# A change to a kernel

A Trainium2 kernel in raw Bass. Each change is traced through the code before it is run; then its result is given, and at the end why.

## The inputs

From the reference program:

~~~python
kernel_name = 'mk_gnn_preln_d4_gnn_r16_704b61'
~~~

The reference program's inputs, by name, type and shape:

~~~text
x: float32 [512, 512]
src: int32 [16384]
dst: int32 [16384]
edge_type_2: int32 [16384]
edge_weight: float32 [16384]
node_vec1: float32 [512, 1]
L0_gnn_W_gcn: float32 [2, 512, 512]
L0_gnn_b_gcn: float32 [2, 512]
L0_gnn_W_mlp: float32 [2, 512, 512]
L0_gnn_b_mlp: float32 [2, 512]
L1_gnn_f_w1: float32 [64, 16]
L1_gnn_f_b1: float32 [16]
L1_gnn_f_w2: float32 [16, 16]
L1_gnn_f_b2: float32 [16]
L1_gnn_s1_w: float32 [4, 16, 512]
L1_gnn_s1_b: float32 [4, 512]
L1_gnn_b1_w: float32 [4, 16, 512]
L1_gnn_b1_b: float32 [4, 512]
L1_gnn_wq: float32 [4, 512, 512]
L1_gnn_bq: float32 [4, 512]
L1_gnn_wk: float32 [4, 512, 512]
L1_gnn_bk: float32 [4, 512]
L1_gnn_wv: float32 [4, 512, 512]
L1_gnn_bv: float32 [4, 512]
L1_gnn_wo: float32 [4, 512, 512]
L1_gnn_bo: float32 [4, 512]
L1_gnn_s2_w: float32 [4, 16, 512]
L1_gnn_s2_b: float32 [4, 512]
L1_gnn_b2_w: float32 [4, 16, 512]
L1_gnn_b2_b: float32 [4, 512]
L1_gnn_m_w1: float32 [4, 512, 512]
L1_gnn_m_b1: float32 [4, 512]
L1_gnn_m_w2: float32 [4, 512, 512]
L1_gnn_m_b2: float32 [4, 512]
L2_gnn_W: float32 [512, 512]
L2_gnn_b: float32 [512]
L2_gnn_diffusion_weights: float32 [4]
L3_gnn_basis1: float32 [30, 512, 512]
L3_gnn_att1: float32 [2, 30]
L3_gnn_gate_w1: float32 [2, 512, 1]
L3_gnn_root1: float32 [512, 512]
L3_gnn_bias1: float32 [512]
L3_gnn_basis2: float32 [30, 512, 512]
L3_gnn_att2: float32 [2, 30]
L3_gnn_gate_w2: float32 [2, 512, 1]
L3_gnn_root2: float32 [512, 512]
L3_gnn_bias2: float32 [512]
~~~

## The kernel

This version passes the check below. Parts that the changes do not touch are left out, as marked.

~~~python
from contextlib import ExitStack
import concourse.bass as bass
from concourse import mybir
ALU = mybir.AluOpType
ACT = mybir.ActivationFunctionType
AX = mybir.AxisListType
F32 = mybir.dt.float32
F32R = mybir.dt.float32r
I32 = mybir.dt.int32
I16 = mybir.dt.int16
U8 = mybir.dt.uint8
P = 128
NODES = 512
D = 512
NT = NODES // P
# ... lines 16 to 33 left out
HEADS = 4
DH = D // HEADS
BLOCKS = 4
FREQS = 32
PERIOD = 16
COND = 16
BASES = 30
QUADS = 4
STRIPS = 4
STRIP = P // STRIPS
GROUPS = 4
ROWS_IN_GROUP = STRIPS
RUN = GROUPS * ROWS_IN_GROUP
SET_ROWS = QUADS * RUN
LAYER_SETS = D // SET_ROWS
SETS = 2 * LAYER_SETS
BLOCK_SETS = 2
EARLY_SETS = 6
PASS_GROUPS = NODES // P * GROUPS
QSLOTS = 3
WINDOW = GROUPS - 1 + STRIP
STEPS = 3
RING = 7
EPS = 1e-5
SCALE = DH ** -0.5
NOEDGE = -1e30
MAGIC = 1.5 * 2 ** 23
TURN = 6.283185
class Tiles:
    def __init__(self, names, base, banks=None):
        self.at = {n: j for j, n in enumerate(names)}
        self.base, self.n, self.banks = base, len(names), banks
        self.end = base + len(names)
    def bank(self, name):
        return self.banks[name] if self.banks else self.at[name] % RING
def l1_order():
    ln = lambda s, t: [("S" + s, t), ("B" + s, t)]
    scores = lambda h: [("s", h, j) for j in range(NT)]
    PT = lambda h: [("PT", h, m) for m in range(NT)]
    o = ln("a", 0) + ln("a", 1) + [("Ta", 0)] + ln("a", 2) + [("Ta", 1), ("v", 0)] + ln("a", 3)
    o += [("Ta", 2), ("v", 1), ("Ta", 3)]
    o += [("q", 0), ("k", 0), ("v", 2)] + scores(0) + [("q", 1), ("k", 1)]
    for h in range(1, HEADS):
        o += PT(h - 1) + ([("v", 3)] if h == 1 else []) + scores(h) + [("PV", h - 1)]
        if h + 1 < HEADS:
            o += [("q", h + 1), ("k", h + 1)]
    o += PT(HEADS - 1) + [("PV", HEADS - 1)]
    o += [("o", 0), ("o", 1)] + ln("b", 0) + ln("b", 1) + [("o", 2), ("Tb", 0), ("Tb", 1)] + ln("b", 2)
    o += [("o", 3)] + ln("b", 3) + [("Tb", 2), ("Tb", 3)]
    o += [("M", m) for m in range(KT)] + [("X", t) for t in range(NT)]
    return o
def program(nc, x_d, src_d, dst_d, type_d, w_d, noise_d, l0, l1, l2, l3, out_d, mix_d, ct_d, x_s):
    top = ExitStack()
    with top:
        def sb(name, shape, dt=F32, ctx=top):
            return ctx.enter_context(nc.sbuf_tensor(name, shape, dt))
# ... lines 90 to 103 stand in the diff
        n3 = Tiles([("T", t) for t in range(4)]
                   + [n for l in range(2) for n in [("g", l)] + [("Z", l, r, t) for r in range(2) for t in range(4)]
                      + [("R", l, t) for t in range(4)]], n2.end)
        def highs(names, base):
            return {n: base + j for j, n in enumerate(names)}, base + len(names)
        hi0, e = highs([n for n in n0.at if n[0] in ("T", "V", "Y", "G", "U") or n[:2] == ("H", 0)], 0)
        HI1 = e
        names1 = [n for n in order1 if n[0] in ("Ta", "v", "q", "k", "PT", "PV", "Tb", "M")]
        hi1 = {n: j for j, n in enumerate(names1)}
        PERH = len(names1)
        hi2, e = highs([n for n in n2.at if n[0] == "T" or n[1] < STEPS], HI1 + BLOCKS * PERH)
        hi3, e = highs([n for n in n3.at if n[0] in ("T", "Z") or (n[0] == "R" and n[1] == 0)], e)
        x = sb("x", [P, NT, D])
        mask = sb("mask", [P, NT, NODES])
        xn0 = mask
        adj = sb("adj", [P, NT, NODES], U8)
        ident = sb("ident", [P, P])
        ones = sb("ones", [P, P])
        sel = sb("sel", [P, 7, P], F32R)
        stk = sb("stk", [P, NODES], F32R)
# ... lines 124 to 132 left out
        mv = sb("mv", [P, NT, 2])
        ve = sb("ve", [P, NT])
        rstd = sb("rstd", [P, NT])
        pace = sb("pace", [P, 64])
        nmean = sb("nmean", [P, NT])
# ... lines 138 to 228 left out
        hv = sb("hv", [P, 2, D], ctx=ec)
        slope = sb("slope", [P, 2, D], ctx=ec)
        ln_c = sb("ln_c", [P, NT, NODES], ctx=ec)
# ... lines 232 to 235 left out
        xl = sb("xl", [P, NT, D], ctx=c1)
# ... lines 237 to 273 left out
        ring = top.enter_context(nc.psum_tensor("ring", [P, RING, 512], F32))
# ... lines 275 to 286 left out
        tile_taken = sem("tile_taken")
# ... lines 288 to 303 left out
        ct_stored = sem("ct_stored")
# ... lines 305 to 318 left out
        cnt_act = sem("cnt_act")
# ... lines 320 to 328 left out
        ln_rstd = sem("ln_rstd")
        ln_xn = sem("ln_xn")
# ... lines 331 to 334 left out
        xl_ready = sem("xl_ready")
# ... lines 336 to 360 left out
        def last_use(w):
            if w < W1:
                return n0.base + n0.at[(("V", 3), ("Y", 3), ("U", 3), ("H", 1, 3))[w]]
            if w < W2:
                i, j = divmod(w - W1, 6)
                return n1.base + i * PER + n1.at[(("v", "q", "k", "o", "M", "X")[j], 3)]
# ... lines 367 to 381 left out
        def set_rows(t):
            if isinstance(t, int) and t < LAYER_SETS:
                return 0, t * SET_ROWS
            return 1, (t - LAYER_SETS) * SET_ROWS
        def quad_place(t, k):
            if isinstance(t, int) and t < EARLY_SETS:
# ... lines 388 to 391 left out
        def pass_quad(k):
            held = mask if k == QSLOTS else quad[:, k, :, :]
            return held[0:QUADS * BASES, :, :]
        @block.sync
        def _(sp):
# ... lines 397 to 420 left out
            vecs = [l0["b_mlp"][0:1], l0["b_gcn"][1:2], l0["b_mlp"][1:2]]
            vecs += [b.rearrange("(a d) -> a d", a=1) for b in (l2["b"], l3["bias"][0], l3["bias"][1])]
            for j, v in zip((0, 2, 3, 4, 5, 6), vecs):
# ... lines 424 to 431 left out
            assert n_small[0] == SMALL
            def load_cond(b, n, ready):
                if ready is not None:
# ... lines 435 to 443 left out
            def load_group(t, k):
                if not isinstance(t, int) or t >= EARLY_SETS:
# ... lines 446 to 479 left out
            for r in range(2):
                sp.dma_start(ct_d[r], CT[r][:]).then_inc(ct_stored, 16)
# ... lines 482 to 486 left out
            sp.wait_ge(tile_taken, n0.end)
            sp.dma_start(rows(x_s), x[:]).then_inc(x_stored, 16)
            def block_loads(i, nxt, last):
# ... lines 490 to 502 left out
                if last:
                    sp.wait_ge(tile_taken, n1.base + i * PER + n1.at[("PT", HEADS - 1, NT - 1)] + 1)
# ... lines 505 to 514 left out
            sp.wait_ge(tile_taken, n2.base)
# ... lines 516 to 523 left out
            for t in range(NT):
                sp.wait_ge(tile_taken, n3.base + n3.at[("R", 1, t)] + 1)
# ... lines 526 to 528 left out
        def _(pool):
# ... lines 530 to 535 left out
            for clear in (ident, ones, half, zero_l):
                v = clear[:].bitcast(F32) if clear is zero_l else clear[:]
                last = g.memset(v, 1.0 if clear is ones else -0.5 if clear is half else 0.0)
# ... lines 539 to 562 left out
            for l in range(2):
                for r in range(2):
                    c = slice(0, WINDOW - STRIP // 2) if r == 0 else slice(WINDOW - STRIP // 2, WINDOW)
                    last = g.tensor_scalar(att_shift[0:QUADS * BASES, l, c], iota[0:QUADS * BASES, c], place[0:QUADS * BASES, r:r + 1],
                                           att[0:QUADS * BASES, l, r:r + 1], ALU.is_equal, ALU.mult)
# ... lines 568 to 591 left out
            def inverse_root(n, t):
                pool.wait_ge(ln_var, n + 1)
                g.tensor_tensor(rstd[:, t:t + 1], ve[:, t:t + 1], half[:, 0:1], ALU.pow).then_inc(ln_rstd, 1)
            pool.wait_ge(const_ready, 3)
            pool.wait_ge(ln_var, NT)
            g.tensor_tensor(rstd[:], ve[:], half[:], ALU.pow).then_inc(ln_rstd, NT)
            pool.wait_ge(ln_rstd, NT)
            g.tensor_tensor(nmean[:], mv[:, :, 0], rstd[:], ALU.mult).then_inc(mean_step, 1)
            pool.wait_ge(mean_step, 1)
            g.tensor_scalar(nmean[:], nmean[:], -1.0, None, ALU.mult).then_inc(ln_xn, NT)
            pool.wait_ge(marks_made, 1)
            low_weight(0, slot(0))
            low_weight(1, slot(1))
            pool.wait_ge(deg_step, 1)
            g.tensor_tensor(dg[:, 2, :], dg[:, 1, :], half[:], ALU.pow).then_inc(deg_pool, 1)
            low_weight(2, slot(2))
            for j in range(NT):
                pool.wait_ge(tile_taken, n0.base + n0.at[("C", j)] + 1)
                g.tensor_scalar(both[:, j, :], both[:, j, :], 1.0, None, ALU.min).then_inc(adj_step, 1)
                pool.wait_ge(adj_step, 2 * j + 1)
                d = both[:, j, j * P:(j + 1) * P]
# ... lines 613 to 621 stand in the diff
                for t in range(NT):
                    inverse_root(i * 8 + (12 + t), t)
                for j in (5, 6):
                    low_weight(i * 6 + (W1 + j), j % 3)
                for t in range(NT):
                    inverse_root(i * 8 + (16 + t), t)
            with pool.Fori(0, BLOCKS) as i:
                block_lows(i)
            for t in range(NT):
                inverse_root(44 + t, t)
            for w in (W3, W3 + 1):
                low_weight(w, slot(w))
            for t in range(NT):
                inverse_root(48 + t, t)
            for w in range(W3 + 2, W3 + 6):
                low_weight(w, slot(w))
        @block.scalar
        def _(act):
            a = nc.scalar
            def load_weight(s, source, freed=None):
                if freed is not None:
# ... lines 643 to 658 left out
            def bank(T, name):
                return ring[:, T.bank(name), :]
            def high(T, base, name, out, func=ACT.Copy, **kw):
                act.wait_ge(tile_ready, base + (T.at[name] + 1))
                src = bank(T, name)
# ... lines 664 to 676 left out
            act.wait_ge(tile_ready, pre.base + pre.at["tab"] + 1)
            a.activation(vals[:, :, 1].bitcast(F32R), ring[:, pre.bank("tab"), 3 * P:4 * P], ACT.Copy).then_inc(whi_ready, 1)
# ... lines 679 to 683 left out
            def distance(s, n, e, count):
                act.wait_ge(onehot_used, n + 1)
                a.activation(ohs[:, s, :], iota[:], ACT.Abs, bias=minus_srcT[:, e]).then_inc(distance_ready, count)
            def same_source(s, n, count):
                act.wait_ge(distance_ready, n + 1)
                a.activation(ohs[:, s, :], ohs[:, s, :].bitcast(F32), ACT.Relu, bias=1.0, scale=-1.0).then_inc(src_ready, count)
# ... lines 690 to 737 left out
            act.wait_ge(ln_xn, NT)
            for t in range(NT):
                a.activation(xn0[:, t, :], x[:, t, :], ACT.Relu, bias=nmean[:, t:t + 1], scale=rstd[:, t:t + 1]).then_inc(h0_hi, 1)
# ... lines 741 to 745 left out
            for t in range(NT):
                high(n0, n0.base, ("T", t), hb_h[0][:, :, t * P:(t + 1) * P])
            hw(1)
            act.wait_ge(emb_step, 4)
            a.activation(rnd[:], noise[:], ACT.Sin, scale=TURN).then_inc(emb_act, 1)
            hw(2)
            for m in range(KT):
                high(n0, n0.base, ("V", m), hb_h[1][:, m, :])
            lw(3)
            act.wait_ge(tile_taken, n0.base + n0.at["z1"] + 1)
            a.activation(sil[0][:], sil[1][:], ACT.Exp, scale=-1.0).then_inc(emb_act, 1)
            for m in range(NT):
                act.wait_ge(deg_step, 7 + m)
                a.activation(An_h[:, m, :], Araw[:, m, :], ACT.Copy).then_inc(deg_act, 1)
            take_set(NT)
            for t in range(NT):
                high(n0, n0.base, ("Y", t), hb_h[0][:, t, :])
            lw(4)
            def log_counts(j):
                act.wait_ge(cnt_step, 2 * j + 2)
                a.activation(ln_c[:, j, :], ln_c[:, j, :], ACT.Ln).then_inc(cnt_act, 1)
            def leak(l, t):
                act.wait_ge(tile_ready, n0.base + n0.at[("H", l, t)] + 1)
# ... lines 769 to 774 stand in the diff
                a.activation(hb_h[1][:, t, :], hv[:, t % 2, :], ACT.Copy).then_inc(hi_ready, 1)
            for m in range(KT):
                high(n0, n0.base, ("G", m), hb_h[0][:, m, :])
            hw(3)
            log_counts(0)
            log_counts(1)
            for m in range(KT):
                high(n0, n0.base, ("U", m), hb_h[1][:, m, :])
                if m + 2 < NT:
                    log_counts(m + 2)
            lw(5)
# ... lines 786 to 794 stand in the diff
                    high(n1, b, name, out, func)
                def hwi(j):
                    high_weight(j % 3, i * 2 + (W1 + j) // 3)
                def lwi(j, freed):
                    source = weight_source(W1 + 6 * i + j) if last else block_weight(i + j // 6, j % 6)
                    load_weight(j % 3, source, freed)
                def after(name):
                    return b + (n1.at[name] + 1)
                def exps(h):
                    pr = probs_of[h % 2]
                    for j in range(NT):
                        act.wait_ge(tile_taken, after(("s", h, j)))
                        a.activation(pr[:, j, :], pr[:, j, :], ACT.Exp, bias=nmin[:, h % 2, j:j + 1], scale=-1.0,
                                     accum_out=rsum[:, h % 2, j:j + 1]).then_inc(exp_ready, 1)
                def norm_rows(s, t):
                    hi(("T" + s, t), yT_h[:, :, t * P:(t + 1) * P])
                def value(t):
                    hi(("v", t), vm_h[:, t, :])
                def query(h):
                    hi(("q", h), qk_h[:, 0, :])
# ... lines 815 to 824 left out
                def scale_probs(h):
                    act.wait_ge(rden_ready, i * (2 * HEADS) + (2 * h + 2))
                    pr = probs_of[h % 2]
                    for j in range(NT):
                        a.activation(pr[:, j, :], pr[:, j, :], ACT.Copy, scale=rden[:, h % 2, j:j + 1]).then_inc(probs_ready, 1)
# ... lines 830 to 870 left out
                for m in range(KT):
                    hi(("M", m), vm_h[:, m, :], ACT.Relu)
# ... lines 873 to 881 left out
            for t in range(NT):
                high(n2, n2.base, ("T", t), y2T_h[:, :, t * P:(t + 1) * P])
# ... lines 884 to 887 left out
            for k in range(1, STEPS):
                hw(W3 + k - 1)
                for t in range(NT):
                    high(n2, n2.base, ("A", k, t), cur_h[:, k % 2, t, :], ACT.Identity, scale=rinv[:, t:t + 1])
# ... lines 892 to 897 left out
            for t in range(NT):
                high(n3, n3.base, ("T", t), hT_h[0][:, :, t * P:(t + 1) * P])
            for l in range(2):
                act.wait_ge(tile_ready, n3.base + n3.at[("g", l)] + 1)
                a.activation(ge[:], ring[:, n3.bank(("g", l)), 0:2 * NT], ACT.Exp, scale=-1.0).then_inc(gate_exp, 1)
                act.wait_ge(gate_step, l + 1)
                for r in range(2):
                    for t in range(NT):
                        high(n3, n3.base, ("Z", l, r, t), Z_h[:, r, t, :], ACT.Identity,
                             scale=gate[:, 2 * t + r:2 * t + r + 1])
                    if l == 0:
                        lw(W3 + 3 + r)
                if l == 0:
                    hw(W3 + 3)
                    for m in range(KT):
                        high(n3, n3.base, ("R", 0, m), hT_h[1][:, m, :], ACT.Relu)
# ... lines 914 to 918 left out
        def _(dve):
# ... lines 920 to 922 left out
            def bank(T, name):
                return ring[:, T.bank(name), :]
            def ready(T, base, name):
                dve.wait_ge(tile_ready, base + (T.at[name] + 1))
            def taken(T, base, name):
                dve.wait_ge(tile_taken, base + (T.at[name] + 1))
            def low(T, base, name, hi_count, out, hi, func=None, scalar=None):
                dve.wait_ge(hi_ready, hi_count + 1)
                src = bank(T, name)
                if len(out.shape) == 3:
                    src = src.rearrange("p (a b) -> p a b", a=out.shape[1])
                if func is None:
                    v.tensor_tensor(out, src, f(hi), ALU.subtract).then_inc(tile_taken, 1)
                else:
                    v.scalar_tensor_tensor(out, src, scalar, f(hi), func, ALU.subtract).then_inc(tile_taken, 1)
# ... lines 938 to 941 left out
            def norm_stats(src, t, n):
                v.bn_stats(stats[:, t, :], src).then_inc(ln_stats, 1)
                dve.wait_ge(ln_stats, n + 1)
                hold()
                v.bn_aggr(mv[:, t, :], stats[:, t, :]).then_inc(ln_mv, 1)
                dve.wait_ge(ln_mv, n + 1)
                v.tensor_scalar(ve[:, t:t + 1], mv[:, t, 1:2], EPS, None, ALU.add).then_inc(ln_var, 1)
            def normalise(out, src, t, n):
                dve.wait_ge(ln_rstd, n + 1)
                v.tensor_scalar(out, src, mv[:, t, 0:1], rstd[:, t:t + 1], ALU.subtract, ALU.mult).then_inc(ln_xn, 1)
# ... lines 952 to 955 left out
            v.tensor_scalar(turn_f[:], turn_no[:], 1.0, None, ALU.mult)
# ... lines 957 to 960 left out
            for r in range(2):
                last = v.tensor_scalar(place[:, r:r + 1], quadno[:], float(GROUPS), float(GROUPS - 1 + r * (STRIP // 2) - CENTRE), ALU.mult, ALU.add)
            last.then_inc(att_step, 1)
            dve.wait_ge(table_ready, 1)
            v.scalar_tensor_tensor(turn_of[:, 2, :], turn_of[:, 0, :], BODY - 1.0, turn_of[:, 1, :], ALU.is_le, ALU.mult
# ... lines 966 to 976 left out
            v.tensor_tensor(turn_hit[:], tile_hit[:].unsqueeze(2).broadcast_to([P, HALVES, TURNS]),
                            turn_of[:, 2, :].unsqueeze(1).broadcast_to([P, HALVES, TURNS]), ALU.mult).then_inc(table_ready, 1)
            v.tensor_copy(half_hit[:], tile_hit[:].unsqueeze(2).broadcast_to([P, HALVES, TURNS])).then_inc(table_ready, 1)
            dve.wait_ge(whi_ready, 1)
            ready(pre, pre.base, "tab")
            tab = bank(pre, "tab")
            v.tensor_scalar(minus_srcT[:], tab[:, 0:P], -1.0, float(CENTRE), ALU.mult, ALU.add)
# ... lines 984 to 986 left out
            v.tensor_tensor(vals[:, :, 3], tab[:, 3 * P:4 * P], vals[:, :, 1], ALU.subtract).then_inc(tile_taken, 1)
            ready(pre, pre.base, "flag")
            hits = bank(pre, "flag")
            v.scalar_tensor_tensor(unit_none[:], hits[:, 4:8:2], 0.0, last_turn[:].broadcast_to([P, 2]), ALU.is_equal, ALU.mult
                                   ).then_inc(unit_step, 1)
            dve.wait_ge(unit_step, 3)
            v.scalar_tensor_tensor(unit_hit[:, 1:3], hits[:, 0:4:2], 1.0, unit_none[:], ALU.min, ALU.max).then_inc(tile_taken, 1)
            ready(pre, pre.base, "rank")
            rank = bank(pre, "rank")
            v.tensor_scalar(unit_rank[:], rank[:, 0:2], float(CENTRE + 1), None, ALU.subtract).then_inc(unit_step, 1)
            v.scalar_tensor_tensor(unit_first[:], rank[:, 2:4], 1.0, first_code[:], ALU.is_equal, ALU.mult).then_inc(tile_taken, 1)
            dve.wait_ge(unit_step, 4)
            for c in range(2):
                v.tensor_scalar(unit_at[:, c, :], iota[:, 0:UNITS], unit_rank[:, c:c + 1], f(unit_hit[:, c + 1:c + 2]), ALU.is_equal, ALU.mult)
                if c == 0:
                    taken(pre, pre.base, "rank")
                    v.tensor_scalar(unit_code[:], unit_first[:], turn_f[:], None, ALU.add).then_inc(unit_step, 1)
            dve.wait_ge(unit_step, 5)
            v.tensor_tensor(unit_codes[:], unit_code[:].unsqueeze(2).broadcast_to([P, 2, WORD]),
                            unit_scale[:].unsqueeze(1).broadcast_to([P, 2, WORD]), ALU.mult).then_inc(unit_step, 1)
            ready(pre, pre.base, "words")
            v.tensor_copy(words[:], bank(pre, "words")[0:1, 0:WORDS + 1]).then_inc(tile_taken, 1)
            dve.wait_ge(tile_taken, pre.end)
            dve.drain().then_inc(flags_ready, 1)
            def selectors():
                v.tensor_scalar(selv[:, 1, :, :], selv[:, 0, :, :], 0.0, None, ALU.is_ge).then_inc(sel_step, 1)
                dve.wait_ge(sel_step, 1)
                v.scalar_tensor_tensor(sel[:].rearrange("p a b -> p (a b)"), selv[:, 0, :, :].rearrange("p a b -> p (a b)"), 1.0,
                                       selv[:, 1, :, :].rearrange("p a b -> p (a b)"), ALU.is_le, ALU.mult).then_inc(sel_step, 1)
                v.tensor_scalar(rowno[:], rowno[:], 1, None, ALU.bitwise_and).then_inc(sel_step, 1)
                dve.wait_ge(sel_step, 3)
                v.tensor_scalar(minus_odd[:], rowno[:], -1.0, None, ALU.mult).then_inc(sel_step, 1)
                ready(n0, n0.base, "vecs")
                gates = bank(n0, "vecs")[:, 0:4 * KT].rearrange("p (l r k) -> p l k r", l=2, r=2)
                bias = bank(n0, "vecs")[:, 4 * KT:5 * KT].unsqueeze(2).broadcast_to([P, KT, 2])
                v.tensor_copy(gwh[:], gates).then_inc(sel_step, 1)
                v.tensor_copy(bgh[:], bias).then_inc(sel_step, 1)
                dve.wait_ge(sel_step, 6)
                v.tensor_tensor(gwl[:], gates, f(gwh[:]), ALU.subtract).then_inc(sel_step, 1)
                v.tensor_tensor(bgl[:], bias, f(bgh[:]), ALU.subtract).then_inc(tile_taken, 1)
                taken(n0, n0.base, "vecs")
                dve.drain().then_inc(sel_step, 1)
            def bias_of_rows():
                ready(n0, n0.base, "c0")
                v.tensor_tensor(bias_raw[0:2, :], bias_raw[0:2, :], bank(n0, "c0")[0:2, :], ALU.add).then_inc(tile_taken, 1)
                taken(n0, n0.base, "c0")
                v.tensor_copy(bias_rows[:], bias_raw[:]).then_inc(sel_step, 1)
                dve.wait_ge(sel_step, 9)
                v.scalar_tensor_tensor(bias_rows[:], f(bias_rows[:]), minus_odd[:], bias_raw[:], ALU.mult, ALU.add).then_inc(sel_step, 1)
            def angles():
                dve.wait_ge(const_ready, 3)
                dve.wait_ge(small_loaded, 16 * SMALL)
                v.tensor_scalar(noise[:], noise[:], freq[:], 1.0 / PERIOD, ALU.mult, ALU.mult).then_inc(emb_step, 1)
                dve.wait_ge(emb_step, 1)
                v.tensor_scalar(noise[:], noise[:], quarter[:], None, ALU.add).then_inc(emb_step, 1)
                dve.wait_ge(emb_step, 2)
                v.tensor_scalar(rnd[:], noise[:], MAGIC, MAGIC, ALU.add, ALU.subtract).then_inc(emb_step, 1)
                dve.wait_ge(emb_step, 3)
                v.tensor_tensor(noise[:], noise[:], rnd[:], ALU.subtract).then_inc(emb_step, 1)
            def silu_argument():
                ready(n0, n0.base, "z1")
                v.tensor_scalar(sil[1][:], bank(n0, "z1")[0:COND, :], fb1[:], None, ALU.add).then_inc(tile_taken, 1)
            def silu():
                dve.wait_ge(emb_act, 2)
                v.tensor_scalar(sil[0][:], sil[0][:], 1.0, None, ALU.add).then_inc(emb_step, 1)
# ... lines 1052 to 1054 left out
                v.tensor_tensor(sil[0][:], sil[0][:], sil[1][:], ALU.mult).then_inc(emb_step, 1)
            def stack_conditioning():
                xn_c = selv[:, 0, 0:NT, :].rearrange("p a b -> p (a b)")
                ready(n0, n0.base, "z2")
                v.tensor_scalar(xn_c, bank(n0, "z2"), cb[:], None, ALU.add).then_inc(tile_taken, 1)
                taken(n0, n0.base, "z2")
                v.tensor_copy(stk[:], xn_c).then_inc(emb_step, 1)
                dve.wait_ge(emb_step, 8)
                v.scalar_tensor_tensor(stk[:], f(stk[:]), minus_low[:], xn_c, ALU.mult, ALU.add).then_inc(emb_step, 1)
            def split_cond(n, count):
# ... lines 1065 to 1067 left out
                v.scalar_tensor_tensor(cond[:, 2 * n:2 * n + 2, :], f(cond[:, 2 * n:2 * n + 2, :]), minus_loww[:], craw[:],
                                       ALU.mult, ALU.add).then_inc(cond_ready, 1)
# ... lines 1070 to 1073 left out
            def destination(half, s, e):
                at = iota[:, bass.ds(half * HALF, HALF)]
                out = ohd[:, s, :, :].rearrange("p a (b d) -> p (a b) d", b=2)
                return v.scalar_tensor_tensor(out, at.unsqueeze(1).broadcast_to([P, 4, HALF]), dstT[:, e],
                                              vals[:, e, :].rearrange("p a b -> p (a b)").unsqueeze(2).broadcast_to([P, 4, HALF]),
                                              ALU.is_equal, ALU.mult)
            def evict(m, r, done):
# ... lines 1081 to 1083 left out
                v.tensor_tensor(Araw[c, m, :], ring[HALF:P, 2 * r + 1:2 * r + 2, :], Araw[c, m, :], ALU.add).then_inc(half_dve, 1)
# ... lines 1085 to 1122 left out
            for t in range(NT):
                dve.wait_ge(ln_stats, t + 1)
                v.bn_aggr(mv[:, t, :], stats[:, t, :]).then_inc(ln_mv, 1)
            dve.wait_ge(ln_mv, NT)
            v.tensor_scalar(ve[:], mv[:, :, 1], EPS, None, ALU.add).then_inc(ln_var, NT)
# ... lines 1128 to 1143 left out
            for t in range(NT):
                c = slice(t * P, (t + 1) * P)
                low_of(("T", t), hb_l[0][:, :, c], hb_h[0][:, :, c])
            angles()
            selectors()
            ready(n0, n0.base, "deg")
            v.tensor_copy(dg[:, 0, :], bank(n0, "deg")[:, 0:2 * NT:2]).then_inc(tile_taken, 1)
            taken(n0, n0.base, "deg")
            v.tensor_scalar(dg[:, 1, :], dg[:, 0, :], 1e-37, None, ALU.max).then_inc(deg_step, 1)
            dve.wait_ge(deg_pool, 1)
            v.scalar_tensor_tensor(dg[:, 3, :], dg[:, 0, :], 0.0, dg[:, 2, :], ALU.is_gt, ALU.mult).then_inc(deg_step, 1)
            dve.wait_ge(deg_step, 2)
            for j in range(NT):
                v.tensor_scalar(diag[:, j, :], ident[:], dg[:, 3, j:j + 1], None, ALU.mult).then_inc(deg_step, 1)
            for m in range(KT):
                low_of(("V", m), hb_l[1][:, m, :], hb_h[1][:, m, :])
            ready(n0, n0.base, "dinv")
            v.tensor_copy(D2[:], bank(n0, "dinv")).then_inc(tile_taken, 1)
            taken(n0, n0.base, "dinv")
            for m in range(NT):
                v.scalar_tensor_tensor(Araw[:, m, :], Araw[:, m, :], dg[:, 3, m:m + 1], D2[:], ALU.mult, ALU.mult).then_inc(deg_step, 1)
            silu_argument()
            bias_of_rows()
            for m in range(NT):
                dve.wait_ge(deg_act, m + 1)
                v.tensor_tensor(An_l[:, m, :], Araw[:, m, :], f(An_h[:, m, :]), ALU.subtract).then_inc(deg_step, 1)
            for t in range(2):
                low_of(("Y", t), hb_l[0][:, t, :], hb_h[0][:, t, :])
            silu()
            for t in range(2, NT):
                low_of(("Y", t), hb_l[0][:, t, :], hb_h[0][:, t, :])
            stack_conditioning()
            def counts(j):
                ready(n0, n0.base, ("C", j))
                C = bank(n0, ("C", j))
                v.tensor_scalar(mask[:, j, :], C, 0.0, NOEDGE, ALU.is_equal, ALU.mult).then_inc(cnt_step, 1)
# ... lines 1180 to 1191 stand in the diff
                dve.wait_ge(leaky_ready, 4 * l + t + 1)
            for t in range(NT):
                leaky(0, t)
                dve.wait_ge(hi_ready, hi0[("H", 0, t)] + 1)
                v.tensor_tensor(hb_l[1][:, t, :], hv[:, t % 2, :], f(hb_h[1][:, t, :]), ALU.subtract).then_inc(tile_taken, 1)
                v.tensor_tensor(CT[0][:, t, :], Csum[:, t, :], CT[1][:, t, :], ALU.subtract).then_inc(ct_ready, 1)
            split_cond(0, 0)
            for m in range(KT):
                low_of(("G", m), hb_l[0][:, m, :], hb_h[0][:, m, :])
            dve.wait_ge(emb_step, 9)
            counts(0)
            counts(1)
            for m in range(KT):
                low_of(("U", m), hb_l[1][:, m, :], hb_h[1][:, m, :])
                if m + 2 < NT:
# ... lines 1207 to 1231 stand in the diff
                def lo(name, out, hi, **kw):
                    low(n1, b, name, hb + hi1[name], out, hi, **kw)
                def stats_of(n, name, t):
                    taken(n1, b, (name, t))
                    norm_stats(xl[:, t, :], t, n)
                def conditioned(s, t):
                    n = i * 8 + (8 + 4 * "ab".index(s) + t)
                    dve.wait_ge(ln_mv, n + 1)
                    ready(n1, b, ("S" + s, t))
                    v.scalar_tensor_tensor(yp[:, t, :], xl[:, t, :], mv[:, t, 0:1], bank(n1, ("S" + s, t)), ALU.subtract,
                                           ALU.mult).then_inc(tile_taken, 1)
                    dve.wait_ge(ln_rstd, n + 1)
                    taken(n1, b, ("S" + s, t))
                    ready(n1, b, ("B" + s, t))
                    v.scalar_tensor_tensor(yp[:, t, :], yp[:, t, :], rstd[:, t:t + 1], bank(n1, ("B" + s, t)), ALU.mult,
                                           ALU.add).then_inc(tile_taken, 1)
                def transposed(s, t):
                    c = slice(t * P, (t + 1) * P)
                    lo(("T" + s, t), yT_l[:, :, c], yT_h[:, :, c])
                def value(t):
                    lo(("v", t), vm_l[:, t, :], vm_h[:, t, :])
                def residual(name, t):
                    ready(n1, b, (name, t))
                    v.tensor_tensor(xl[:, t, :], xl[:, t, :], bank(n1, (name, t)), ALU.add).then_inc(tile_taken, 1)
                def masked(h):
                    if h == 1:
                        dve.wait_ge(x_stored, 16)
                    for j in range(NT):
                        ready(n1, b, ("s", h, j))
                        hold()
                        v.tensor_tensor_reduce(out=probs_of[h % 2][:, j, :], in0=bank(n1, ("s", h, j)), in1=mask[:, j, :],
                                               scale=-SCALE, scalar=3e38, op0=ALU.add, op1=ALU.min,
                                               accum_out=nmin[:, h % 2, j:j + 1]).then_inc(tile_taken, 1)
                def inverse_sums(h):
# ... lines 1266 to 1269 left out
                    v.tensor_tensor(rden[:, h % 2, :], rden[:, h % 2, :], hasedge[:], ALU.mult).then_inc(rden_ready, 1)
# ... lines 1271 to 1285 left out
                v.scalar_tensor_tensor(brow[:], f(brow[:]), minus_odd[:], braw[:], ALU.mult, ALU.add).then_inc(brow_ready, 1)
# ... lines 1287 to 1334 left out
            dve.wait_ge(tile_taken, n2.base)
            dve.wait_ge(x_loaded, 32)
            for t in range(NT):
                v.tensor_tensor(x[:, t, :], x[:, t, :], xl[:, t, :], ALU.add).then_inc(l2_step, 1)
            dve.wait_ge(ln_rstd, 44)
            for t in range(NT):
                dve.wait_ge(l2_step, STEPS + t + 1)
                norm_stats(x[:, t, :], t, 44 + t)
            for t in range(NT):
                normalise(y2[:, t, :], x[:, t, :], t, 44 + t)
                dve.wait_ge(ln_xn, 2 * NT + t + 1)
                v.tensor_scalar(y2[:, t, :], y2[:, t, :], 0.0, None, ALU.max).then_inc(y_ready, 1)
            v.tensor_copy(adj_r[:], adj[:]).then_inc(l2_step, 1)
            for t in range(NT):
                c = slice(t * P, (t + 1) * P)
                low(n2, n2.base, ("T", t), hi2[("T", t)], y2T_l[:, :, c], y2T_h[:, :, c])
            base = STEPS + NT + 1
            for t in range(NT):
                dve.wait_ge(hi_ready, hi2[("A", 0, t)] + 1)
                v.tensor_scalar(acc2[:, t, :], bank(n2, ("A", 0, t)), dw[:, 0:1], None, ALU.mult).then_inc(l2_step, 1)
                low(n2, n2.base, ("A", 0, t), hi2[("A", 0, t)], cur_l[:, 0, t, :], cur_h[:, 0, t, :])
            for k in range(1, STEPS + 1):
                for t in range(NT):
# ... lines 1358 to 1363 left out
                    ins = v.scalar_tensor_tensor(acc2[:, t, :], bank(n2, name), rdw[:, k - 1, t:t + 1], acc2[:, t, :], ALU.mult, ALU.add)
                    if k < STEPS:
                        ins.then_inc(l2_step, 1)
                        low(n2, n2.base, name, hi2[name], cur_l[:, k % 2, t, :], cur_h[:, k % 2, t, :], func=ALU.mult,
                            scalar=rinv[:, t:t + 1])
                    else:
                        ins.then_inc(tile_taken, 1)
            for t in range(NT):
                taken(n2, n2.base, ("A", STEPS, t))
                v.scalar_tensor_tensor(x[:, t, :], acc2[:, t, :], 0.0, x[:, t, :], ALU.max, ALU.add).then_inc(l2_step, 1)
            base += 4 * STEPS
            for t in range(NT):
                dve.wait_ge(l2_step, base + t + 1)
                norm_stats(x[:, t, :], t, 48 + t)
            for t in range(NT):
                normalise(y3[:, t, :], x[:, t, :], t, 48 + t)
                dve.wait_ge(ln_xn, 3 * NT + t + 1)
                v.tensor_scalar(y3[:, t, :], y3[:, t, :], 0.0, None, ALU.max).then_inc(y_ready, 1)
            for t in range(NT):
                c = slice(t * P, (t + 1) * P)
                low(n3, n3.base, ("T", t), hi3[("T", t)], hT_l[0][:, :, c], hT_h[0][:, :, c])
# ... lines 1385 to 1387 left out
            for l in range(2):
                dve.wait_ge(gate_exp, l + 1)
                v.tensor_scalar(gate[:], ge[:], 1.0, None, ALU.add).then_inc(tile_taken, 1)
                taken(n3, n3.base, ("g", l))
                v.reciprocal(gate[:], gate[:]).then_inc(gate_step, 1)
                dve.wait_ge(gate_step, l + 1)
                for r in range(2):
                    for t in range(NT):
                        name = ("Z", l, r, t)
                        low(n3, n3.base, name, hi3[name], Z_l[:, r, t, :], Z_h[:, r, t, :], func=ALU.mult,
                            scalar=gate[:, 2 * t + r:2 * t + r + 1])
                for t in range(NT):
                    name = ("R", l, t)
                    if l == 0:
                        low(n3, n3.base, name, hi3[name], hT_l[1][:, t, :], hT_h[1][:, t, :], func=ALU.max, scalar=0.0)
                    else:
                        ready(n3, n3.base, name)
                        v.tensor_tensor(x[:, t, :], x[:, t, :], bank(n3, name), ALU.add).then_inc(tile_taken, 1)
        @block.tensor
        def _(pe):
# ... lines 1408 to 1414 stand in the diff
                return ring[:, T.bank(name), :]
            def taken(T, base, name):
                pe.wait_ge(tile_taken, base + (T.at[name] + 1))
            def multiply(out, pairs):
                for n, (l, r) in enumerate(pairs):
                    last = te.matmul(out, l, r, start=n == 0, stop=n == len(pairs) - 1)
                return last
            def three(lh, ll, rh, rl):
                return [(lh, rh), (lh, rl), (ll, rh)]
            def cols(ap, k, m):
                return ap[:, k, m * P:(m + 1) * P]
            def bias_to_rows(j, rows_ap):
                return (sel[:, j, :], rows_ap[:])
            def bias_to_columns(j, rows_ap, m):
                return (rows_ap[:, m * P:(m + 1) * P], sel[:, j:j + 1, :].broadcast_to([P, NT, P]))
            def transposes(out, ins):
                for n, ap in enumerate(ins):
                    last = te.transpose(out[:, n * P:(n + 1) * P], ap, ident[:])
                return last
            def mix_group(t, k):
# ... lines 1435 to 1452 left out
            transposes(ring[:, pre.bank("tab"), :], [efl[:, 0, :], efl[:, 1, :], efl[:, 2, :], ewt[:]]).then_inc(tile_ready, 1)
            pe.wait_ge(unit_step, 2)
            pe.wait_ge(ones_ready, 1)
            out = ring[:, pre.bank("flag"), :]
# ... lines 1457 to 1465 left out
            taken(pre, pre.base, "flag")
            out = ring[:, pre.bank("rank"), :]
# ... lines 1468 to 1470 left out
            out = ring[0:1, pre.bank("words"), :]
# ... lines 1472 to 1555 left out
            for t in range(NT):
                pe.wait_ge(h0_hi, t + 1)
                transposes(begin(n0, B, ("T", t)), [cols(xn0, t, k) for k in range(KT)]).then_inc(tile_ready, 1)
            pe.wait_ge(small_loaded, 16 * SMALL)
            te.transpose(begin(n0, B, "vecs")[:, 0:VECS * KT], vec_rows[:], ident[0:VECS * KT, 0:VECS * KT]).then_inc(tile_ready, 1)
# ... lines 1561 to 1565 left out
            taken(n0, B, ("T", NT - 1))
            for m in range(KT):
                out = begin(n0, B, ("V", m))
# ... lines 1569 to 1571 left out
            out = begin(n0, B, "deg")
# ... lines 1573 to 1576 left out
            for m in range(KT):
                out = ring[:, n0.bank(("V", m)), :]
# ... lines 1579 to 1582 left out
            out = begin(n0, B, "dinv")
# ... lines 1584 to 1587 left out
            te.matmul(begin(n0, B, "z1")[0:COND, :], fw1[:], rnd[:], start=True, stop=True).then_inc(tile_ready, 1)
# ... lines 1589 to 1592 left out
            multiply(begin(n0, B, "c0")[0:2, :], [p for k in range(KT) for p in three(bgh[:, k, :], bgl[:, k, :], wh[s][:, k, :], wl[s][:, k, :])]
                     ).then_inc(tile_ready, 1)
            mix_groups(1)
            taken(n0, B, ("V", KT - 1))
# ... lines 1597 to 1603 left out
            taken(n0, B, ("Y", NT - 1))
            for t in range(NT):
                tile0(("H", 0, t), [bias_to_rows(0, bias_rows)] + products(An_h, An_l, t, hb_h[0], hb_l[0]))
            mix_groups(1)
            taken(n0, B, ("H", 0, NT - 1))
            for m in range(KT):
                tile0(("G", m), products(hb_h[1], hb_l[1], m, An_h, An_l))
            mix_groups(1)
            counts(0)
            counts(1)
            s = slot(2)
            pe.wait_ge(weight_lo, 3)
            taken(n0, B, ("G", KT - 1))
            for m in range(KT):
                tile0(("U", m), [bias_to_columns(2, bias_rows, m)] + products(wh[s], wl[s], m, hb_h[0], hb_l[0]))
                if m + 2 < NT:
                    counts(m + 2)
            s = slot(3)
            mix_groups(1)
            pe.wait_ge(weight_lo, 4)
            taken(n0, B, ("U", KT - 1))
# ... lines 1625 to 1631 stand in the diff
                def weight(j):
                    pe.wait_ge(weight_lo, i * 6 + (W1 + j + 1))
                    return wh[j % 3], wl[j % 3]
                def done(name):
                    taken(n1, b, name)
                def tile(name, pairs):
                    multiply(begin(n1, b, name), pairs).then_inc(tile_ready, 1)
                def condition(s, t):
                    n = "ab".index(s)
                    if t == 0:
                        pe.wait_ge(cond_ready, i * 2 + (n + 1))
                    tile(("S" + s, t), [(stk[:, t * P:(t + 1) * P], cond[:, 2 * n, :])])
                    tile(("B" + s, t), [(stk[:, t * P:(t + 1) * P], cond[:, 2 * n + 1, :])])
                def transpose_rows(s, t):
                    done(("B" + s, t))
                    out = begin(n1, b, ("T" + s, t))
                    transposes(out, [cols(yp, t, k) for k in range(KT)]).then_inc(tile_ready, 1)
                def part(out, pairs, first=False, last=False):
                    for n, (l, r) in enumerate(pairs):
                        ins = te.matmul(out, l, r, start=first and n == 0, stop=last and n == len(pairs) - 1)
                    return ins
                def rows_product(name, t, lh, ll, w, bias):
                    tile((name, t), [bias_to_rows(bias, brow)] + [p for k in range(KT) for p in
                         three(cols(lh, k, t), cols(ll, k, t), w[0][:, k, :], w[1][:, k, :])])
                def columns_product(name, m, w, rh, rl, bias):
                    tile((name, m), [bias_to_columns(bias, brow, m)] + [p for k in range(KT) for p in
                         three(cols(w[0], k, m), cols(w[1], k, m), rh[:, k, :], rl[:, k, :])])
                def value(t, w):
                    done(("Ta", t))
                    out = begin(n1, b, ("v", t))
# ... lines 1662 to 1675 left out
                def probs_T(h):
                    for m in range(NT):
                        if m == 0:
                            pe.wait_ge(probs_ready, i * 16 + (4 * h + 4))
                        out = begin(n1, b, ("PT", h, m))
                        transposes(out, [cols(probs_of[h % 2], j, m) for j in range(NT)]).then_inc(tile_ready, 1)
                def mean_value(h):
                    out = begin(n1, b, ("PV", h))
# ... lines 1684 to 1690 left out
                def hidden(m, half, w):
                    out = begin(n1, b, ("M", m)) if half == 0 else bank_of(("M", m))
# ... lines 1693 to 1698 left out
                def bank_of(name):
                    return ring[:, n1.bank(name), :]
# ... lines 1701 to 1737 left out
                for t in range(2):
                    outs[t] = begin(n1, b, ("o", t))
# ... lines 1740 to 1771 left out
                for t in range(NT):
                    out = begin(n1, b, ("X", t))
# ... lines 1774 to 1785 left out
            for t in range(NT):
                pe.wait_ge(y_ready, t + 1)
                transposes(begin(n2, B, ("T", t)), [cols(y2, t, k) for k in range(KT)]).then_inc(tile_ready, 1)
# ... lines 1789 to 1791 left out
            for t in range(NT):
                taken(n2, B, ("T", t))
# ... lines 1794 to 1796 left out
            for k in range(1, STEPS + 1):
                c = (k - 1) % 2
                mix_group(SETS - (2 if k == 1 else 1), (3, 0, 1)[k - 1])
                taken(n2, B, ("A", k - 1, NT - 1))
# ... lines 1801 to 1806 left out
            for t in range(NT):
                pe.wait_ge(y_ready, NT + t + 1)
                transposes(begin(n3, B, ("T", t)), [cols(y3, t, k) for k in range(KT)]).then_inc(tile_ready, 1)
            for l in range(2):
                h, hl = hT_h[l], hT_l[l]
                taken(n3, B, ("T", NT - 1) if l == 0 else ("R", 0, KT - 1))
# ... lines 1813 to 1827 left out
                taken(n3, B, ("Z", l, 1, NT - 1))
# ... lines 1829 to 1845 left out
_L3 = [f"{n}{l}" for l in (1, 2) for n in ("basis", "att", "gate_w", "root", "bias")]
_INS = (["x", "src", "dst", "edge_type_2", "edge_weight", "node_vec1"] + [f"L0_gnn_{n}" for n in _L0]
        + [f"L1_gnn_{n}" for n in _L1] + [f"L2_gnn_{n}" for n in _L2] + [f"L3_gnn_{n}" for n in _L3])
def kernel(**inputs):
# ... lines 1850 to 1866 left out
    l3 = {n: [d[f"L3_gnn_{n}{l}"] for l in (1, 2)] for n in ("basis", "att", "gate_w", "root", "bias")}
# ... lines 1868 to 1870 left out
~~~

## The check

Each version is built for the chip and then run in the instruction-level simulator with its race detector on. The run must end, and the outputs must be finite and agree with the reference within bounds. A version can fail by a data race, a semaphore race, a deadlock, NaN or inf, wrong values, a read of memory that it has not written, or a refusal by the build. The simulator fills memory that was never written with NaN and refuses most reads of bytes that still belong to an earlier tile.

## Change 1, to the kernel above

~~~diff
--- before.py
+++ after.py
@@ -90,14 +90,15 @@
         def sem(name):
             return top.enter_context(nc.semaphore(name))
         pre = Tiles(["tab", "flag", "rank", "words"], 0, {"tab": 4, "flag": 5, "rank": 6, "words": 5})
-        n0 = Tiles([("T", t) for t in range(4)] + ["vecs", "deg"] + [("V", m) for m in range(4)] + ["dinv", "z1", "c0"]
+        n0_names = ([("T", t) for t in range(4)] + ["vecs", "deg"] + [("V", m) for m in range(4)] + ["dinv", "z1", "c0"]
                    + [("Y", t) for t in range(4)] + ["z2"] + [("H", 0, t) for t in range(4)] + [("G", t) for t in range(4)]
                    + [("C", 0), ("C", 1), ("U", 0), ("C", 2), ("U", 1), ("C", 3), ("U", 2), ("U", 3)]
-                   + [("H", 1, t) for t in range(4)], pre.end)
+                   + [("H", 1, t) for t in range(4)])
+        n0 = Tiles(n0_names, pre.end)
         n0.banks = {n: (j + 4) % RING for n, j in n0.at.items()}
         order1 = l1_order()
         n1 = Tiles(order1, n0.end)
-        assert n1.n % RING == 0
+        assert n1.n % RING == 0 and (n0.bank(n0_names[-1]) + 1) % RING == 0
         PER = n1.n
         n2 = Tiles([("T", t) for t in range(4)] + [("A", k, t) for k in range(STEPS + 1) for t in range(4)],
                    n1.base + BLOCKS * PER)
@@ -613,9 +614,13 @@
                 g.tensor_tensor(d, d, ident[:], ALU.add).then_inc(adj_step, 1)
             for w in range(3, W1 + 1):
                 low_weight(w, slot(w))
-            for t in range(NT):
-                inverse_root(NT + 2 * t, t)
-                inverse_root(NT + 2 * t + 1, t)
+            for t in range(NT + 1):
+                if t < NT:
+                    inverse_root(NT + 2 * t, t)
+                    pool.wait_ge(ln_rstd, NT + 2 * t + 1)
+                    g.tensor_scalar(nmean[:, t:t + 1], mv[:, t, 0:1], rstd[:, t:t + 1], -1.0, ALU.mult, ALU.mult).then_inc(ln_xn, 1)
+                if t:
+                    inverse_root(NT + 2 * t - 1, t - 1)
             def block_lows(i):
                 for j in (1, 2, 3, 4):
                     low_weight(i * 6 + (W1 + j), j % 3)
@@ -769,6 +774,9 @@
                 if t >= 2 or l:
                     act.wait_ge(leaky_ready, 4 * l + t - 1)
                 a.activation(slope[:, t % 2, :], bank(n0, ("H", l, t)), ACT.Copy, scale=0.01).then_inc(slope_ready, 1)
+            def block_input(t):
+                act.wait_ge(ln_xn, NT + t + 1)
+                a.activation(xl[:, t, :], x[:, t, :], ACT.Relu, bias=nmean[:, t:t + 1], scale=rstd[:, t:t + 1]).then_inc(xl_ready, 1)
             for t in range(NT):
                 leak(0, t)
                 act.wait_ge(leaky_ready, t + 1)
@@ -786,9 +794,13 @@
             take_set(NT + 1)
             hw(4)
             for t in range(NT):
-                leak(1, t)
                 act.wait_ge(adj_step, 2 * t + 2)
                 a.activation(adj[:, t, :], both[:, t, :], ACT.Copy, accum_out=rowsum[:, 0, t:t + 1]).then_inc(row_sums, 1)
+            for t in range(NT):
+                leak(1, t)
+                if t:
+                    block_input(t - 1)
+            block_input(NT - 1)
             def block_highs(i, last):
                 b = i * PER + n1.base
                 def hi(name, out, func=ACT.Copy):
@@ -1180,12 +1192,6 @@
                 v.tensor_scalar(ln_c[:, j, :], C, 1.0, None, ALU.max).then_inc(cnt_step, 1)
                 v.reduce_max(rowsum[:, 1, j:j + 1], C, AX.X).then_inc(row_tops, 1)
                 v.tensor_tensor(both[:, j, :], C, Csum[:, j, :], ALU.add).then_inc(tile_taken, 1)
-            def block_input(t):
-                normalise(xl[:, t, :], x[:, t, :], t, NT + 2 * t)
-                dve.wait_ge(ln_xn, NT + t + 1)
-                v.tensor_scalar(xl[:, t, :], xl[:, t, :], 0.0, None, ALU.max).then_inc(xl_ready, 1)
-                dve.wait_ge(xl_ready, t + 1)
-                norm_stats(xl[:, t, :], t, NT + 2 * t + 1)
             def leaky(l, t):
                 dve.wait_ge(slope_ready, 4 * l + t + 1)
                 v.tensor_tensor(hv[:, t % 2, :], bank(n0, ("H", l, t)), slope[:, t % 2, :], ALU.max).then_inc(leaky_ready, 1)
@@ -1207,25 +1213,27 @@
                     counts(m + 2)
             dve.wait_ge(row_tops, NT)
             v.tensor_scalar(hasedge[:], rowsum[:, 1, :], 1.0, None, ALU.min)
-            for t in range(NT):
-                leaky(1, t)
-                v.tensor_tensor(x[:, t, :], x[:, t, :], hv[:, t % 2, :], ALU.add).then_inc(tile_taken, 1)
-                if t:
-                    block_input(t - 1)
-                else:
-                    for j in range(NT):
-                        dve.wait_ge(cnt_act, j + 1)
-                        v.scalar_tensor_tensor(mask[:, j, :], ln_c[:, j, :], 1.0 / SCALE, mask[:, j, :], ALU.mult, ALU.add)
-                taken(n0, n0.base, ("H", 1, t))
-                norm_stats(x[:, t, :], t, NT + 2 * t)
-            block_input(NT - 1)
+            for j in range(NT):
+                dve.wait_ge(cnt_act, j + 1)
+                v.scalar_tensor_tensor(mask[:, j, :], ln_c[:, j, :], 1.0 / SCALE, mask[:, j, :], ALU.mult, ALU.add)
             split_cond(1, 1)
-            dve.wait_ge(ct_stored, 32)
             dve.wait_ge(row_sums, NT)
             v.reciprocal(rinv[:], rowsum[:, 0, :]).then_inc(cnt_step, 1)
             dve.wait_ge(cnt_step, 2 * NT + 1)
             for k in range(STEPS):
                 v.tensor_scalar(rdw[:, k, :], rinv[:], dw[:, k + 1:k + 2], None, ALU.mult).then_inc(l2_step, 1)
+            def block_input_stats(t):
+                dve.wait_ge(xl_ready, t + 1)
+                norm_stats(xl[:, t, :], t, NT + 2 * t + 1)
+            for t in range(NT):
+                leaky(1, t)
+                v.tensor_tensor(x[:, t, :], x[:, t, :], hv[:, t % 2, :], ALU.add).then_inc(tile_taken, 1)
+                taken(n0, n0.base, ("H", 1, t))
+                norm_stats(x[:, t, :], t, NT + 2 * t)
+                if t:
+                    block_input_stats(t - 1)
+            block_input_stats(NT - 1)
+            dve.wait_ge(ct_stored, 32)
             with dve.Fori(0, BLOCKS) as i:
                 b = i * PER + n1.base
                 hb = i * PERH + HI1
@@ -1408,7 +1416,7 @@
             te = nc.tensor
             def begin(T, base, name):
                 j = T.at[name]
-                if j >= RING or not isinstance(base, int):
+                if j >= RING or T is n1:
                     pe.wait_ge(tile_taken, base + (j - RING + 1))
                 elif j == 0:
                     pe.wait_ge(tile_taken, base)
@@ -1625,7 +1633,6 @@
             for t in range(NT):
                 tile0(("H", 1, t), [bias_to_rows(3, bias_rows)] + products(hb_h[1], hb_l[1], t, wh[s], wl[s]))
             assert not early
-            pe.wait_ge(tile_taken, n1.base)
             pe.wait_ge(emb_step, 9)
             def attention_block(i):
                 b = i * PER + n1.base
~~~

### Trace

1. Hunks in order.
 - `n0_names` is pulled out, and the assert gains `(n0.bank(n0_names[-1]) + 1) % RING == 0`.
 - Pool: the roots for the last part of n0 are reordered and `nmean[:, t]` is added. It touches `ln_rstd`, `ln_var`, `ln_xn`, `rstd`, `mv`.
 - ACT: a new `block_input(t)` reads `x`, `nmean`, `rstd`, writes `xl`, increments `xl_ready`.
 - ACT: the `adj` copies with `row_sums` run before all `leak(1, t)`, and block inputs are interleaved with the leaks.
 - DVE: the old `block_input` (normalise, max, stats) is removed.
 - DVE: the mask loop, `split_cond(1, 1)`, `rinv` and `rdw` come before the `leaky(1, t)` loop. `block_input_stats` is new, and `ct_stored` is waited for last.
 - PE: `begin` tests `T is n1`, and the wait for `tile_taken >= n1.base` is removed.

2. The assert. `n0_names` has 4+2+4+3+4+1+4+4+8+4 = 38 names. The last has j = 37 and bank (37+4) % 7 = 6, and (6+1) % 7 = 0. The assert holds. `n0.banks` is set before it is used, so the name lookup works.

3. `begin` for n1. Can block 0 open a bank that n0 still holds? For j = 0 the wait is `tile_taken >= base - 6`, so the n0 tile at local index 31 has been taken. Its bank is (31+4) % 7 = 0, the bank of n1's j = 0. For j = 6 the wait is `base`, so n0's index 37 (bank 6) has been taken. Each wait covers the same bank's last holder. For n2 and n3 the base is an int, and their branch is unaltered. This closes.

4. The new ACT instruction. `Relu(rstd*x + nmean)` needs nmean = -mean*rstd. Pool computes `mv * rstd * -1.0` with a [P,1] pointer and an immediate, all in SBUF. The sum is right, and the later `ln_xn` base is kept: 4 at the start plus 4 from Pool gives 8, and the later normalise waits for `2 * NT + t + 1`. No fault here as long as the producers advance.

5. The ACT reorder. `adj` copies wait for `adj_step >= 2 * t + 2`. Pool supplies these from its j loop once `("C", j)` is taken, which is before its loop over roots. DVE now waits for `row_sums >= NT` before leaky(1, 0), and ACT makes all four before leak(1, 0). That order has no cycle in the printed lines. The source lines of `split_cond` are left out, so its new place is not settled here.

6. DVE's statistics counts. On entry, the first LN has a loop `bn_aggr(...).then_inc(ln_mv, 1)` for four t, then `wait_ge(ln_mv, NT)`, so `ln_mv` = 4. The `ln_stats` producers of that first LN are left out. The total is consistent with 4: after eight more stats the attention blocks use n from 12, and the later stage waits for `ln_rstd` 44 = 12 + 4*8.

7. Running the new DVE loop.
 - t = 0: `norm_stats(x[:, 0], 0, 4)`. `bn_stats` takes `ln_stats` to 5, and the wait is n+1 = 5. `bn_aggr` takes `ln_mv` to 5, wait 5. `ln_var` becomes 5. No input stats, since `if t:` is false.
 - t = 1: leaky(1, 1), the add into x, then `norm_stats(x[:, 1], 1, 6)`. `bn_stats` takes `ln_stats` to 6, but the following line is `dve.wait_ge(ln_stats, n + 1)`, which asks for 7.
 
 Which instruction makes the seventh? It would be n = 5, `block_input_stats(0)`, and that stands after this `norm_stats` in the same DVE program. In the old code `block_input(t - 1)`, with its stats n = 5, ran before `norm_stats(x, t, NT + 2 * t)`, so the order was 4, 5, 6, 7. The new order is 4, 6, 5, 8, 7, 10, 9, 11, while the numbers still assume the old one.

8. Could the left-out first-LN lines have raised `ln_stats` higher than 4? Even then the next wait in that call, `dve.wait_ge(ln_mv, n + 1)`, asks for 7. The printed `ln_mv` increments amount to 4 + 1 + 1 = 6. The wait on `ln_mv` thus blocks independently of the unseen lines.

9. Pool, traced the same way. At t = 0, `inverse_root(4, 0)` waits for `ln_var >= 5`, raises `ln_rstd` to 5, the wait for `NT + 2*0 + 1` = 5 passes, and nmean column 0 is made. At t = 1, `inverse_root(6, 1)` waits for `ln_var >= 7`. DVE has posted 5 and stands in its own wait. Even if that root ran, `ln_rstd` would be 6, and the next line waits for 7, whose supplier `inverse_root(5, 0)` is a later statement of the same Pool stream. This is a second wait on a later instruction of its own queue.

10. Effect on the others. ACT obtains `ln_xn` = 5 and runs block_input(0), so `xl_ready` = 1, but block_input(1) needs `ln_xn` = 6 from Pool. DVE never reaches `block_input_stats(0)`. PE waits for `tile_taken` past H(1, 1), since H(1, 2) is never taken. SP waits for `tile_taken >= n0.end`. All engines stop.

11. Is there a race before that point? ACT's write of `xl[:, 0]` follows `ln_xn` 5, which follows Pool's root, DVE's stats and the add into x. Before the change DVE wrote the same bytes while `hv` and the CT buffers were live, so those do not alias it. `ln_c` is read by DVE's mask loop before leaky(1, 0), hence queued before the stats that release ACT. `nmean` column 0 was last read by ACT's `xn0` activations, which PE and DVE had to finish long before. `mv[:, 0]` is read by Pool before ACT's `xl_ready`, which gates its rewrite. No earlier race stands in the printed lines.

12. Weighing. The statistics order is fixed in the code, so the self-wait in `norm_stats(..., 6)` is met on every schedule. The Pool wait for `ln_rstd` 7 is a second certain block behind it. A possible problem with `split_cond` moved earlier would also show as a stall. The forecast is a hang at the second row tile of the H(1, t) phase, before any output is stored.

Verdict before the run: it deadlocks (chance of passing: 3 in 100).

### Result

The version deadlocked.

~~~text
DeadlockException: Deadlock detected!
simulate(): machine quiescent with 28 timeline(s) still parked — deadlock:
  core 0 I-214: parked on SemWait { wait: SyncWait { sync_type: semaphore, id: 111, ant_name: Some("tile_taken"), wait_mode: sem_ge_imm, wait_value: Some(42), wait_reg: None }, receive_overhead_ns: 0 }
  core 0 I-2589: parked on SemWait { wait: SyncWait { sync_type: semaphore, id: 161, ant_name: Some("ln_xn"), wait_mode: sem_ge_imm, wait_value: Some(6), wait_reg: None }, receive_overhead_ns: 8 }
  core 0 I-5328: parked on SemWait { wait: SyncWait { sync_type: semaphore, id: 157, ant_name: Some("ln_stats"), wait_mode: sem_ge_imm, wait_value: Some(7), wait_reg: None }, receive_overhead_ns: 7 }
[cut]
~~~

## Trying a fix

Step 7 found it: I-5328 wants `ln_stats` 7, the `norm_stats` wait at n = 6; I-2589 wants `ln_xn` 6, step 10's starved `block_input(1)`. Step 9's Pool order has the same slip. The message is cut. Program order must match the numbers on both engines.

~~~diff
--- before.py
+++ after.py
@@ -616,10 +616,10 @@
                 low_weight(w, slot(w))
             for t in range(NT + 1):
+                if t:
+                    inverse_root(NT + 2 * t - 1, t - 1)
                 if t < NT:
                     inverse_root(NT + 2 * t, t)
                     pool.wait_ge(ln_rstd, NT + 2 * t + 1)
                     g.tensor_scalar(nmean[:, t:t + 1], mv[:, t, 0:1], rstd[:, t:t + 1], -1.0, ALU.mult, ALU.mult).then_inc(ln_xn, 1)
-                if t:
-                    inverse_root(NT + 2 * t - 1, t - 1)
             def block_lows(i):
                 for j in (1, 2, 3, 4):
@@ -1230,7 +1230,7 @@
                 v.tensor_tensor(x[:, t, :], x[:, t, :], hv[:, t % 2, :], ALU.add).then_inc(tile_taken, 1)
                 taken(n0, n0.base, ("H", 1, t))
-                norm_stats(x[:, t, :], t, NT + 2 * t)
                 if t:
                     block_input_stats(t - 1)
+                norm_stats(x[:, t, :], t, NT + 2 * t)
             block_input_stats(NT - 1)
             dve.wait_ge(ct_stored, 32)
~~~

DVE now posts statistics 4, 5, 6 through 11 and Pool takes its roots in that order, so each wait counts earlier increments only. `block_input_stats(t - 1)` needs `block_input(t - 1)`, which ACT issues after `leak(1, t)` and which needs only row t - 1's `nmean`, so no cycle appears. The totals stay 12, as `conditioned` expects. The risk is a fault hidden behind the hang, such as `rinv` or `rdw` sharing bytes with `hv`; the layout is unprinted. Chance of passing: 85 in 100.

The patched version passed the check.

The run confirms that the swap ends the hang and that values agree; the patched version was not run on a chip. It cures the fault on DVE and Pool, untested apart, but gives up an overlap: `norm_stats` on row t of `x` now waits for row t - 1's `xl_ready`. Renumbering the calls could keep it. "Needs only row t - 1's `nmean`" is false: `scale=rstd[:, t:t + 1]` and `x` are read too. Both are made before that `nmean`, so there is still no cycle.

## Why change 1 failed

The deciding rule comes from the code: a semaphore wait needs its count from increments that have run or can still run. Each `norm_stats` posts one increment to each of `ln_stats`, `ln_mv` and `ln_var`, and waits on the first two for a number fixed by its caller. Before the change, `block_input(t - 1)` ran its `norm_stats` before that of row t of `x`, in the order of the numbers; the change put it after.

A chip would hang too: by the code, the awaited increment lies behind its own wait. This was not run.

The trace in hindsight. The forecast was right, and by the real cause. Steps 7 and 10 decided it, and the message agrees with both.

Step 9's second block, Pool waiting for `ln_rstd` 7 ahead of `inverse_root(5, 0)`, does not show in the cut message. The patched version lacks it: Pool's roots run 4, 5, 6, 7, 8, 9, 10, 11.

Step 11 rested on left-out aliasing. The passing run settles that in the simulator only, along with `split_cond`'s new place in step 5.

To carry over. When a change reorders calls that share a counting semaphore and take hand-numbered wait values, list the new issue order on each engine, the consumer's too, and check that each wait still counts the increment it needs and asks for none that lies behind it.
